# Order of the late f1 projections and the first attention tiles on the tensor engine

A Trainium2 kernel in raw Bass, reviewed for correctness before it was run.

## The reference

~~~python
import numpy as np
import jax
import jax.numpy as jnp
def _softmax(x, axis=-1):
    return jax.nn.softmax(x, axis=axis)
def _gelu(x):
    return jax.nn.gelu(x, approximate=True)
def _silu(x):
    return jax.nn.silu(x)
def _sigmoid(x):
    return jax.nn.sigmoid(x)
def _layernorm(x, axis=-1, eps=1e-05):
    m = jnp.mean(x, axis=axis, keepdims=True)
    v = jnp.var(x, axis=axis, keepdims=True)
    return (x - m) / jnp.sqrt(v + eps)
def _scatter_add(tgt, idx, src, axis=0):
    return tgt.at[idx].add(src)
def _segment_sum(src, seg, n):
    return jax.ops.segment_sum(src, seg, n)
kernel_name = 'mk_adj_resnorm_d4_adj_r2_817e0f'
def setup_inputs(seed: int=0):
    np.random.seed(seed)
    _w = jnp.asarray
    def _rec_inputs():
        import jax
        import jax.numpy as jnp
        _gk = jax.random.key(seed)
        x = -0.001003 + 1 * jax.random.normal(jax.random.fold_in(_gk, 1), (2048, 256), jnp.float32)
        _w = (1.0 + jnp.arange(2048, dtype=jnp.float32)) ** (-0.5)
        _w = _w / _w.mean()
        _pij = jnp.clip(0.0078125 * _w[:, None] * _w[None, :], 0.0, 1.0)
        _a = jax.random.uniform(jax.random.fold_in(_gk, 2), (2048, 2048)) < _pij
        _a = jnp.logical_or(_a, jnp.eye(2048, dtype=bool))
        _af = _a.astype(jnp.float32)
        adj = _af
        return (x, adj)
    x, adj = _rec_inputs()
    def _L0_gnn_setup():
        import jax, jax.numpy as jnp
        import numpy as np
        N, F, H = (1536, 256, 4)
        D = F // H
        ALPHA = 0.5
        EPS = 1e-06
        def _batchnorm(x, gamma, beta):
            m = jnp.mean(x, axis=0)
            v = jnp.var(x, axis=0)
            return (x - m) * jax.lax.rsqrt(v + EPS) * gamma + beta
        def _masked_softmax(scores, mask):
            s = jnp.where(mask, scores, -jnp.inf)
            att = jax.nn.softmax(s, axis=-1)
            return jnp.where(mask, att, 0.0)
        def _mlp_block(x, Wm, bm, g, b):
            h = jax.nn.elu(x @ Wm.T + bm) + x
            return _batchnorm(h, g, b)
        key = jax.random.key(seed)
        ks = jax.random.split(key, 12)
        X = jax.random.normal(ks[0], (N, F), dtype=jnp.float32)
        eye = jnp.eye(N, dtype=jnp.float32)
        local = (jax.random.uniform(ks[1], (N, N)) < 32.0 / N).astype(jnp.float32)
        local = jnp.clip(local + eye, 0.0, 1.0)
        longr = (jax.random.uniform(ks[2], (N, N)) < 16.0 / N).astype(jnp.float32)
        longr = jnp.clip(longr + eye, 0.0, 1.0)
        W = jax.random.normal(ks[3], (H, D, D), dtype=jnp.float32) * 0.1
        V = jax.random.normal(ks[4], (H, 2, D, 1), dtype=jnp.float32) * 0.1
        return {'X': X, 'local_pattern': local, 'long_range_pattern': longr, 'W': W, 'V': V, 'enc_bn_gamma': jnp.ones((F,), jnp.float32), 'enc_bn_beta': jnp.zeros((F,), jnp.float32), 'enc_mlp_W': jax.random.normal(ks[5], (F, F), dtype=jnp.float32) * 0.02, 'enc_mlp_b': jnp.zeros((F,), jnp.float32), 'enc_mlp_bn_gamma': jnp.ones((F,), jnp.float32), 'enc_mlp_bn_beta': jnp.zeros((F,), jnp.float32), 'dec_mlp_W': jax.random.normal(ks[6], (F, F), dtype=jnp.float32) * 0.02, 'dec_mlp_b': jnp.zeros((F,), jnp.float32), 'dec_mlp_bn_gamma': jnp.ones((F,), jnp.float32), 'dec_mlp_bn_beta': jnp.zeros((F,), jnp.float32)}
    _L0_gnn_all = _L0_gnn_setup()
    _L0_gnn_in = {k: v for k, v in _L0_gnn_all.items() if k in ('W', 'V', 'enc_bn_gamma', 'enc_bn_beta', 'enc_mlp_W', 'enc_mlp_b', 'enc_mlp_bn_gamma', 'enc_mlp_bn_beta', 'dec_mlp_W', 'dec_mlp_b', 'dec_mlp_bn_gamma', 'dec_mlp_bn_beta')}
    del _L0_gnn_all
    def _L1_gnn_setup():
        import jax, jax.numpy as jnp
        import numpy as np
        N = 4096
        DIN = 256
        DOUT = 256
        key = jax.random.key(seed)
        k1, k2, k3 = jax.random.split(key, 3)
        H_in = jax.random.normal(k1, (N, DIN), dtype=jnp.float32)
        u = jax.random.uniform(k2, (N, N), dtype=jnp.float32)
        upper = (u < 0.005).astype(jnp.float32)
        upper = jnp.triu(upper, k=1)
        A = upper + upper.T
        limit = np.sqrt(6.0 / (DIN + DOUT)).astype(np.float32)
        W = jax.random.uniform(k3, (DIN, DOUT), dtype=jnp.float32, minval=-limit, maxval=limit)
        return {'H_in': H_in, 'A': A, 'W': W}
    _L1_gnn_all = _L1_gnn_setup()
    _L1_gnn_in = {k: v for k, v in _L1_gnn_all.items() if k in ('W',)}
    del _L1_gnn_all
    def _L2_gnn_setup():
        import jax, jax.numpy as jnp
        import numpy as np
        N = 4096
        DIM_IN = 256
        DIM_Q = 256
        DIM_K = 256
        key = jax.random.key(seed)
        ks = jax.random.split(key, 9)
        s = 0.02
        return {'x': jax.random.normal(ks[0], (N, DIM_IN), dtype=jnp.float32), 'adj_matrix': jax.random.normal(ks[1], (N, N), dtype=jnp.float32), 'spatial_matrix': jax.random.normal(ks[2], (N, N), dtype=jnp.float32), 'Wq': jax.random.normal(ks[3], (DIM_IN, DIM_Q), dtype=jnp.float32) * s, 'bq': jax.random.normal(ks[4], (DIM_Q,), dtype=jnp.float32) * s, 'Wk': jax.random.normal(ks[5], (DIM_IN, DIM_K), dtype=jnp.float32) * s, 'bk': jax.random.normal(ks[6], (DIM_K,), dtype=jnp.float32) * s, 'Wv': jax.random.normal(ks[7], (DIM_IN, DIM_K), dtype=jnp.float32) * s, 'bv': jax.random.normal(ks[8], (DIM_K,), dtype=jnp.float32) * s}
    _L2_gnn_all = _L2_gnn_setup()
    _L2_gnn_in = {k: v for k, v in _L2_gnn_all.items() if k in ('Wq', 'bq', 'Wk', 'bk', 'Wv', 'bv')}
    del _L2_gnn_all
    def _L3_gnn_setup():
        import jax, jax.numpy as jnp
        import numpy as np
        EPS = 1e-08
        key = jax.random.key(seed)
        k1, k2, k3, k4 = jax.random.split(key, 4)
        N, IN, OUT = (4096, 256, 256)
        x = jax.random.normal(k1, (N, IN), dtype=jnp.float32)
        adj = jax.random.uniform(k2, (N, N), dtype=jnp.float32)
        W = jax.random.normal(k3, (OUT, IN), dtype=jnp.float32) * (1.0 / np.sqrt(IN))
        b = jax.random.normal(k4, (OUT,), dtype=jnp.float32) * 0.01
        return {'x': x, 'adj': adj, 'W': W, 'b': b}
    _L3_gnn_all = _L3_gnn_setup()
    _L3_gnn_in = {k: v for k, v in _L3_gnn_all.items() if k in ('W', 'b')}
    del _L3_gnn_all
    return {'x': x, 'adj': adj, 'L0_gnn_W': _L0_gnn_in['W'], 'L0_gnn_V': _L0_gnn_in['V'], 'L0_gnn_enc_bn_gamma': _L0_gnn_in['enc_bn_gamma'], 'L0_gnn_enc_bn_beta': _L0_gnn_in['enc_bn_beta'], 'L0_gnn_enc_mlp_W': _L0_gnn_in['enc_mlp_W'], 'L0_gnn_enc_mlp_b': _L0_gnn_in['enc_mlp_b'], 'L0_gnn_enc_mlp_bn_gamma': _L0_gnn_in['enc_mlp_bn_gamma'], 'L0_gnn_enc_mlp_bn_beta': _L0_gnn_in['enc_mlp_bn_beta'], 'L0_gnn_dec_mlp_W': _L0_gnn_in['dec_mlp_W'], 'L0_gnn_dec_mlp_b': _L0_gnn_in['dec_mlp_b'], 'L0_gnn_dec_mlp_bn_gamma': _L0_gnn_in['dec_mlp_bn_gamma'], 'L0_gnn_dec_mlp_bn_beta': _L0_gnn_in['dec_mlp_bn_beta'], 'L1_gnn_W': _L1_gnn_in['W'], 'L2_gnn_Wq': _L2_gnn_in['Wq'], 'L2_gnn_bq': _L2_gnn_in['bq'], 'L2_gnn_Wk': _L2_gnn_in['Wk'], 'L2_gnn_bk': _L2_gnn_in['bk'], 'L2_gnn_Wv': _L2_gnn_in['Wv'], 'L2_gnn_bv': _L2_gnn_in['bv'], 'L3_gnn_W': _L3_gnn_in['W'], 'L3_gnn_b': _L3_gnn_in['b']}
def reference(x, adj, L0_gnn_W, L0_gnn_V, L0_gnn_enc_bn_gamma, L0_gnn_enc_bn_beta, L0_gnn_enc_mlp_W, L0_gnn_enc_mlp_b, L0_gnn_enc_mlp_bn_gamma, L0_gnn_enc_mlp_bn_beta, L0_gnn_dec_mlp_W, L0_gnn_dec_mlp_b, L0_gnn_dec_mlp_bn_gamma, L0_gnn_dec_mlp_bn_beta, L1_gnn_W, L2_gnn_Wq, L2_gnn_bq, L2_gnn_Wk, L2_gnn_bk, L2_gnn_Wv, L2_gnn_bv, L3_gnn_W, L3_gnn_b):
    import jax
    import jax.numpy as jnp
    def _L0_gnn_ref(X, local_pattern, long_range_pattern, W, V, enc_bn_gamma, enc_bn_beta, enc_mlp_W, enc_mlp_b, enc_mlp_bn_gamma, enc_mlp_bn_beta, dec_mlp_W, dec_mlp_b, dec_mlp_bn_gamma, dec_mlp_bn_beta):
        import jax, jax.numpy as jnp
        import numpy as np
        N, F, H = (1536, 256, 4)
        D = F // H
        ALPHA = 0.5
        EPS = 1e-06
        def _batchnorm(x, gamma, beta):
            m = jnp.mean(x, axis=0)
            v = jnp.var(x, axis=0)
            return (x - m) * jax.lax.rsqrt(v + EPS) * gamma + beta
        def _masked_softmax(scores, mask):
            s = jnp.where(mask, scores, -jnp.inf)
            att = jax.nn.softmax(s, axis=-1)
            return jnp.where(mask, att, 0.0)
        def _mlp_block(x, Wm, bm, g, b):
            h = jax.nn.elu(x @ Wm.T + bm) + x
            return _batchnorm(h, g, b)
        n = X.shape[0]
        Xh = X.reshape(n, H, D).transpose(1, 0, 2)
        Xw = jnp.einsum('hnd,hde->hne', Xh, W)
        f1 = jnp.einsum('hnd,hd->hn', Xw, V[:, 0, :, 0])
        f2 = jnp.einsum('hnd,hd->hn', Xw, V[:, 1, :, 0])
        sig = jax.nn.sigmoid(f1[:, :, None] + f2[:, None, :])
        lmask = (local_pattern != 0)[None]
        gmask = (long_range_pattern != 0)[None]
        local_att = _masked_softmax(local_pattern[None] * sig, lmask)
        long_att = _masked_softmax(long_range_pattern[None] * sig, gmask)
        att = ALPHA * long_att + (1.0 - ALPHA) * local_att
        Xa = jnp.einsum('hij,hjd->hid', att, Xw)
        Xc = Xa.transpose(1, 0, 2).reshape(n, F)
        Xn = _batchnorm(Xc, enc_bn_gamma, enc_bn_beta)
        emb = _mlp_block(Xn, enc_mlp_W, enc_mlp_b, enc_mlp_bn_gamma, enc_mlp_bn_beta)
        Yh = emb.reshape(n, H, D).transpose(1, 0, 2)
        Y = jnp.einsum('hij,hjd->hid', att, Yh)
        Y = jnp.einsum('hnd,hed->hne', Y, W)
        Yc = Y.transpose(1, 0, 2).reshape(n, F)
        Yc = jax.nn.elu(Yc)
        out = _mlp_block(Yc, dec_mlp_W, dec_mlp_b, dec_mlp_bn_gamma, dec_mlp_bn_beta)
        return out
    def _L1_gnn_ref(H_in, A, W):
        import jax, jax.numpy as jnp
        import numpy as np
        N = 4096
        DIN = 256
        DOUT = 256
        A_ = A + jnp.eye(A.shape[0], dtype=A.dtype)
        d_inv_sqrt = jax.lax.rsqrt(A_.sum(axis=1))
        A_norm = A_ * d_inv_sqrt[:, None] * d_inv_sqrt[None, :]
        H_out = jnp.matmul(jnp.matmul(A_norm, H_in), W)
        return jax.nn.relu(H_out)
    def _L2_gnn_ref(x, adj_matrix, spatial_matrix, Wq, bq, Wk, bk, Wv, bv):
        import jax, jax.numpy as jnp
        import numpy as np
        N = 4096
        DIM_IN = 256
        DIM_Q = 256
        DIM_K = 256
        query = x @ Wq + bq
        key = x @ Wk + bk
        value = x @ Wv + bv
        scale = 1.0 / jnp.sqrt(jnp.asarray(query.shape[-1], dtype=query.dtype))
        a = query @ key.T * scale
        a = a + adj_matrix + spatial_matrix
        attn = jax.nn.softmax(a, axis=-1)
        return attn @ value
    def _L3_gnn_ref(x, adj, W, b):
        import jax, jax.numpy as jnp
        import numpy as np
        EPS = 1e-08
        deg = adj.sum(axis=1)
        dis = (deg + EPS) ** (-0.5)
        a_norm = dis[:, None] * adj * dis[None, :]
        h = a_norm @ x
        return h @ W.T + b
    x = _layernorm(x + _L0_gnn_ref(x, adj, adj, L0_gnn_W, L0_gnn_V, L0_gnn_enc_bn_gamma, L0_gnn_enc_bn_beta, L0_gnn_enc_mlp_W, L0_gnn_enc_mlp_b, L0_gnn_enc_mlp_bn_gamma, L0_gnn_enc_mlp_bn_beta, L0_gnn_dec_mlp_W, L0_gnn_dec_mlp_b, L0_gnn_dec_mlp_bn_gamma, L0_gnn_dec_mlp_bn_beta), axis=-1)
    x = _layernorm(x + _L1_gnn_ref(x, adj, L1_gnn_W), axis=-1)
    x = _layernorm(x + _L2_gnn_ref(x, adj, adj, L2_gnn_Wq, L2_gnn_bq, L2_gnn_Wk, L2_gnn_bk, L2_gnn_Wv, L2_gnn_bv), axis=-1)
    x = _layernorm(x + _L3_gnn_ref(x, adj, L3_gnn_W, L3_gnn_b), axis=-1)
    return x
_drawn_inputs = setup_inputs
def setup_inputs(seed=0):
    import zlib
    import numpy as np
    out = dict(_drawn_inputs(seed))
    spreads = {'L0_gnn_enc_bn_gamma': (1.0, 0.2),
     'L0_gnn_enc_bn_beta': (0.0, 2.0),
     'L0_gnn_enc_mlp_b': (0.0, 0.8),
     'L0_gnn_enc_mlp_bn_gamma': (1.0, 0.2),
     'L0_gnn_enc_mlp_bn_beta': (0.0, 0.423),
     'L0_gnn_dec_mlp_b': (0.0, 0.706),
     'L0_gnn_dec_mlp_bn_gamma': (1.0, 0.2),
     'L0_gnn_dec_mlp_bn_beta': (0.0, 0.1)}
    factors = {'L2_gnn_Wq': 8.0, 'L2_gnn_bq': 8.0, 'L2_gnn_Wk': 8.0, 'L2_gnn_bk': 64.0, 'L3_gnn_b': 6.589}
    for name, (base, spread) in spreads.items():
        noise = np.random.default_rng([zlib.crc32(name.encode()), seed]).standard_normal(out[name].shape)
        drawn = base * np.exp(spread * noise) if base else spread * noise
        out[name] = jnp.asarray(drawn.astype(out[name].dtype))
    for name, factor in factors.items():
        out[name] = (out[name] * factor).astype(out[name].dtype)
    return out
~~~

## The kernel before

This version passed the check below.

Parts that the change does not touch are left out, as marked.

~~~python
from contextlib import ExitStack
import concourse.bass as bass
from concourse import mybir
ACT = mybir.ActivationFunctionType
ALU = mybir.AluOpType
AX = mybir.AxisListType
F32 = mybir.dt.float32
BF16 = mybir.dt.bfloat16
P = 128
N = 2048
F = 256
H = 4
D = F // H
NB = N // P
FB = F // P
CH = 512
NC = N // CH
BPC = CH // P
EPS_BN = 1e-6
EPS_LN = 1e-5
EPS_DEG = 1e-8
MOVING = 96
GB = BPC
NG = NB // GB
TINY = 1e-30
PER_BANK = 6
HEAD_BANKS = 3
W_ENC, W_DEC, W_L1, W_Q, W_K, W_V, W_L3 = range(7)
G_ENC, B_ENC, BIAS_ENC, G_ENC2, B_ENC2, BIAS_DEC, G_DEC, B_DEC, BIAS_Q, BIAS_K = range(10)
def gnn_stack(nc, x, xT, adjT, wbd, wtbd, v0rep, v1, weights, params, rows, out):
    with ExitStack() as ctx:
        def sb(name, shape, dt=F32):
            return ctx.enter_context(nc.sbuf_tensor(name, shape, dt))
        def sem(name):
            return ctx.enter_context(nc.semaphore(name))
# ... lines 36 to 104 left out
        ps = ctx.enter_context(nc.psum_tensor("ps", [P, 8, CH], F32))
# ... lines 106 to 158 left out
        PAIR = 2 * NB
        PASS = 2 * PAIR
# ... lines 161 to 520 left out
                                          ALU.subtract, ALU.mult)
                ins.then_inc(ln_done, 1)
            def cut_scale(cut, ln, g, rem):
                v.wait_ge(ln_done, g + (NG * ln + 1))
                v.tensor_tensor(rem, x_now[:, bass.ds(GB * g, GB), :],
                                dinv[:, cut, bass.ds(g, 1), :].rearrange("p a b -> p (a b)").unsqueeze(2).broadcast_to([P, GB, F]),
                                ALU.mult).then_inc(cut_rest[0], 1)
            def cut_less(cut, g, s, rem):
                v.wait_ge(part_ready[s - 1], g + (NG * cut + 1))
                v.tensor_tensor(rem, rem, parts[cut][s - 1][:, bass.ds(GB * g, GB), :], ALU.subtract).then_inc(cut_rest[s], 1)
            for t in range(NG + 4):
                if t < NG:
                    v.wait_ge(full["l0"], 2 * t + 2)
                    for b in range(GB):
                        o = (b % 2) * F
                        ins = v.bn_stats(ln_st[:, t % 2, b, :], ps[:, 2 * t + b // 2, o:o + F])
                    ins.then_inc(ln_stats, 1)
                    ln_measure(0, t, t % 2)
                if 0 <= t - 1 < NG:
                    cut_scale(0, 0, t - 1, rest[0][:, (t - 1) * GB:t * GB, :])
                if t < NG:
                    v.wait_ge(ln_rstd, t + 1)
                    v.scalar_tensor_tensor(ln_shift[:, t % 2, :], ln_mv[:, t % 2, :, 0], -1.0, ln_rs[:, t % 2, :],
                                           ALU.mult, ALU.mult).then_inc(ln_shift_ready, 1)
                for s in (1, 2):
                    g = t - 1 - s
                    if 0 <= g < NG:
                        cut_less(0, g, s, rest[0][:, g * GB:(g + 1) * GB, :])
            def gcn_tail(layer, ln):
                with v.Fori(0, NG) as g:
                    for t in range(GB):
                        z = ps[:, 2 + t // 2:3 + t // 2, (t % 2) * F:(t % 2) * F + F]
                        row = nodes[:, bass.ds(GB * g + t, 1), :]
                        d = dinv[:, layer, bass.ds(g, 1), t]
                        if t % 2 == 0:
                            v.wait_ge(full["z"], 2 * g + (8 * layer + t // 2 + 3))
                        if layer:
                            ins = v.scalar_tensor_tensor(row, z, d, row_s[:, 1:2, :], ALU.mult, ALU.add)
                        else:
                            ins = v.tensor_scalar(row, z, d, 0.0, ALU.mult, ALU.max)
                        if t % 2:
                            ins.then_inc(kept["z"], 1)
                    v.wait_ge(kept["z"], 2 * g + (8 * layer + 2 + 2))
                    rows_g = x_now[:, bass.ds(GB * g, GB), :]
                    v.tensor_tensor(rows_g, rows_g, nodes[:, bass.ds(GB * g, GB), :], ALU.add).then_inc(z_added, 1)
                    wait_apart(z_added, g + (NG * layer + 1))
                    for t in range(GB):
                        ins = v.bn_stats(ln_st[:, 0:1, t, :], x_now[:, bass.ds(GB * g + t, 1), :])
                    ins.then_inc(ln_stats, 1)
                    ln_measure(ln, g, 0)
                    ln_apply(ln, g, 0)
            gcn_tail(0, 1)
            self_loops(ALU.subtract)
            for k in range(16):
                i, c = divmod(k % 8, FB)
                dst = (feat_2 if k < 8 else feat_3)[:, c, i * CH:(i + 1) * CH]
                bank = chunk_bank(i) + c
                v.wait_ge(full["qk"], k + 1)
                if k < 8:
                    ins = v.tensor_scalar(dst, ps[:, bank, :], par[:, BIAS_Q, c:c + 1], 1.0 / 16, ALU.add, ALU.mult)
                else:
                    ins = v.tensor_scalar(dst, ps[:, bank, :], par[:, BIAS_K, c:c + 1], None, ALU.add)
                ins.then_inc(kept["qk"], 1)
            def keep_values(k):
                v.wait_ge(full["v"], k + 1)
                v.tensor_tensor(nodes[:, 2 * k:2 * k + 2, :], ps[:, 4 + k % 4, :].rearrange("p (b f) -> p b f", b=2),
                                row_s[:, 0:1, :].broadcast_to([P, 2, F]), ALU.add).then_inc(kept["v"], 1)
            def row_max(ib, b):
                v.wait_ge(s_full, ib + 1)
                v.tensor_reduce(neg_max[:, b:b + 1], ps[:, 0:4, :], AX.XY, ALU.max, negate=True).then_inc(max_ready, 1)
            def tail(ib, b):
                for q, bank in ((1, 5), (3, 4)):
                    v.wait_ge(t_full, 4 * ib + (q + 1))
                    v.tensor_copy(prob_t[:, b, q * BPC:(q + 1) * BPC, :],
                                  ps[:, bank, :].rearrange("p (k i) -> p k i", k=BPC)).then_inc(t_dve, 1)
            def finish(ib, t):
                v.wait_ge(p_ready, ib + 1)
                v.reciprocal(row_inv[:, bass.ds(ib, 1)], row_sum[:, bass.ds(ib, 1)]).then_inc(inv_ready, 1)
                v.wait_ge(o_full, ib + 1)
                v.wait_ge(inv_ready, ib + 1)
                v.scalar_tensor_tensor(x_now[:, bass.ds(ib, 1), :], ps[:, 7:8, 0:F], row_inv[:, bass.ds(ib, 1)],
                                       x_now[:, bass.ds(ib, 1), :], ALU.mult, ALU.add).then_inc(o_kept, 1)
                wait_apart(o_kept, ib + 1)
                ins = v.bn_stats(ln_st[:, 0:1, t, :], x_now[:, bass.ds(ib, 1), :])
                if t == GB - 1:
                    ins.then_inc(ln_stats, 1)
            def attend_group(g):
                for t in range(GB):
                    tail(GB * g + t, t % 2)
                    if not (isinstance(g, int) and t == GB - 1):
                        row_max(GB * g + (t + 1), (t + 1) % 2)
                    finish(GB * g + t, t)
                ln_measure(2, g, 0)
                ln_apply(2, g, 0)
                cut_scale(1, 2, g, rest[1])
                for s in range(3):
                    if s:
                        cut_less(1, g, s, rest[1])
                    v.wait_ge(cut_rest[s], g + (NG + 1))
                    v.tensor_copy(parts[1][s][:, bass.ds(GB * g, GB), :], rest[1]).then_inc(part_ready[s], 1)
            for k in range(4):
                keep_values(k)
            row_max(0, 0)
            for k in range(4, 8):
                keep_values(k)
            with v.Fori(0, NG - 1) as g:
                attend_group(g)
            attend_group(NG - 1)
            gcn_tail(1, 3)
        @block.tensor
        def _(pe):
            def feature_product(st, w, src, first=lambda k: None):
                for i in range(NC):
                    for e in range(FB):
                        k = i * FB + e
                        first(k)
                        for f in range(FB):
                            mm = pe.matmul(ps[:, k, :], w_all[:, w, f, e * P:(e + 1) * P],
                                           src[:, f, i * CH:(i + 1) * CH], start=f == 0, stop=f == FB - 1)
                        mm.then_inc(full[st], 1)
            def heads_to_features(st, ps_no):
                for c in range(FB):
                    for i in range(NC):
                        k = c * NC + i
                        pe.wait_ge(acc_kept, 4 * ps_no + (3 if k < HEAD_BANKS else 4))
                        if ps_no and k >= 6:
                            pe.wait_ge(kept["deg"], 2)
                        for t in range(BPC):
                            mm = pe.transpose(ps[:, k, t * P:(t + 1) * P],
                                              nodes[:, i * BPC + t, c * P:(c + 1) * P], ident[:])
                        mm.then_inc(full[st], 1)
            def to_nodes(st, src, first=lambda k: None):
                for k in range(8):
                    first(k)
                    for b in (2 * k, 2 * k + 1):
                        for c in range(FB):
                            mm = pe.transpose(ps[:, k, (b % 2) * F + c * P:(b % 2) * F + (c + 1) * P],
                                              src[:, c, b * P:(b + 1) * P], ident[:])
                    mm.then_inc(full[st], 1)
            pe.wait_ge(in_h, 64)
            for h in range(H):
                mm = pe.matmul(ps[:, 7, h * P:(h + 1) * P], wtbd_s[:, h // 2, :], v0_s[:, h, :], start=True, stop=True)
            mm.then_inc(full["wv"], 1)
            for c in range(FB):
                mm = pe.matmul(ps[:, 6, 2 * c:2 * c + 2], wtbd_s[:, c, :], v1_s[:, c, :], start=True, stop=True)
            mm.then_inc(full["wv"], 1)
            pe.wait_ge(in_x, 32)
            def f1_chunk(h, i, bank):
                pe.matmul(ps[:, bank, :], wv0_s[:, h, :], x_t[:, h // 2, i * CH:(i + 1) * CH],
                          start=True, stop=True).then_inc(full["f1"], 1)
            def xw_block(b):
                if b > 4:
                    pe.wait_ge(kept["xw"], b - 3)
                elif b:
                    pe.wait_ge(kept["f1"], b % 4 + 1)
                for c in range(FB):
                    mm = pe.matmul(ps[:, xw_bank(b), c * (P + 2):(c + 1) * (P + 2)], x_t[:, c, b * P:(b + 1) * P],
                                   wbd_x[:, c, :], start=True, stop=True)
                mm.then_inc(full["xw"], 1)
            pe.wait_ge(kept["wv"], 2)
            xw_block(0)
            for i in range(NC):
                f1_chunk(0, i, i)
            pe.wait_ge(kept["xw"], 1)
            for i in range(NC):
                f1_chunk(1, i, 4 + i)
            for b in range(1, NB):
                xw_block(b)
            def attend(ps_no, pair):
                wid = D + 1
                g0 = PASS * ps_no + PAIR * pair
                def open_banks(banks):
                    for b in banks:
                        pe.matmul(ps[:, b, :], zeros_b[:, 0:P], zeros_b[:], start=True, stop=True, skip_group_check=True)
                def tile(m, k):
                    pe.wait_ge(mov_ready, 4 * m + (g0 + k + 1))
                    for b in range(NB):
                        if b % (NB // 2) == 0:
                            pe.wait_ge(mask_done, 8 * m + (2 * (g0 + k) + b // (NB // 2) + 1))
                        o = (b % PER_BANK) * wid
                        mm = pe.matmul(ps[:, HEAD_BANKS * (k % 2) + b // PER_BANK, o:o + MOVING],
                                       att[:, k, b * P:(b + 1) * P], mov_s[:, k, :],
                                       start=False, stop=True, skip_group_check=True)
                    mm.then_inc(att_free, 1)
                def degrees(m):
                    for u in range(2):
                        for t in range(2):
                            mm = pe.matmul(ps[:, 6 + t, :], ones_b[:],
                                           adj_t[:, bass.ds(2 * m + u, 1), (2 * pair + t) * CH:(2 * pair + t + 1) * CH],
                                           start=False, stop=True, skip_group_check=True)
                    mm.then_inc(full["deg"], 1)
                for k in range(4):
                    if not g0 and k == 0:
                        pe.wait_ge(kept["xw"], NB)
                    if not g0 and k == 1:
                        pe.wait_ge(kept["f1"], 2 * NC)
                    if k < 2:
                        if g0:
                            pe.wait_ge(acc_kept, 2 * (2 * ps_no + pair - 1) + k + 1)
                        open_banks(range(HEAD_BANKS * k, HEAD_BANKS * (k + 1)))
                    tile(0, k)
                    if not g0:
                        for n in (2 * k, 2 * k + 1):
                            if k:
                                pe.wait_ge(f1_late, n - 1)
                            f1_chunk(2 + n // NC, n % NC, 6 + n % 2)
                if ps_no:
                    if pair:
                        pe.wait_ge(kept["deg"], 1)
                    open_banks((6, 7))
                    degrees(0)
                with pe.Fori(1, NB // 2) as m:
                    for k in range(4):
                        tile(m, k)
                    if ps_no:
                        degrees(m)
            pe.wait_ge(consts, 6)
            attend(0, 0)
            attend(0, 1)
            heads_to_features("xcT", 0)
            pe.wait_ge(in_w, 64)
            pe.wait_ge(kept["xcT"], 8)
            feature_product("enc", W_ENC, feat_1, first=lambda k: pe.wait_ge(bn_done, 2 * (k // 4) + 2))
            def emb_ready(k):
                pe.wait_ge(bn_done, 4 + 2 * (k // 4) + 2)
                pe.wait_ge(kept["enc"], k + 1)
            to_nodes("emb", feat_2, first=emb_ready)
            pe.wait_ge(kept["emb"], 8)
            attend(1, 0)
            attend(1, 1)
            heads_to_features("yT", 1)
            for c in range(FB):
                for i in range(NC):
                    pe.wait_ge(kept["yT"], c * NC + i + 1)
                    pe.matmul(ps[:, c * NC + i, :], wtbd_s[:, c, :], feat_1[:, c, i * CH:(i + 1) * CH],
                              start=True, stop=True).then_inc(full["yw"], 1)
            def dec_ready(k):
                pe.wait_ge(kept["yw"], k + 1)
                pe.wait_ge(elu_done, 8 + NC + k // FB + 1)
            feature_product("dec", W_DEC, feat_2, first=dec_ready)
            for k in range(8):
                pe.wait_ge(kept["dec"], k + 1)
                pe.matmul(ps[:, k, :], ident[:], x_now[:, 2 * k:2 * k + 2, :], start=True, stop=False,
                          skip_group_check=True)
            for k in range(8):
                pe.wait_ge(bn_done, 8 + 2 * (k // 4) + 2)
                for b in (2 * k, 2 * k + 1):
                    for c in range(FB):
                        o = (b % 2) * F + c * P
                        mm = pe.matmul(ps[:, k, o:o + P], feat_1[:, c, b * P:(b + 1) * P], ident[:],
                                       start=False, stop=True, skip_group_check=True)
                mm.then_inc(full["l0"], 1)
            def gcn(layer, w):
                def ax_part(m, c, s, j):
                    return pe.matmul(ps[:, c, :], parts[layer][s][:, j, c * P:(c + 1) * P],
                                     adj_t[:, j, bass.ds(m * CH, CH)], start=s == 0 and j == 0,
                                     stop=j == NB - 1 and s == 2, skip_group_check=True)
                def ax(m, c):
                    pe.wait_ge(kept["ax"], FB * m + (8 * layer + c + 1))
                    for s in range(3):
                        for j in range(NB):
                            mm = ax_part(m, c, s, j)
                    mm.then_inc(full["ax"], 1)
                def z(m):
                    pe.wait_ge(kept["ax"], FB * m + (8 * layer + 2 + 2))
                    for k in range(2):
                        pe.wait_ge(kept["z"], 2 * m + (8 * layer + k + 1))
                        for b in (2 * k, 2 * k + 1):
                            for f in range(FB):
                                mm = pe.matmul(ps[:, 2 + k, (b % 2) * F:(b % 2) * F + F], ax_chunk[:, f, b * P:(b + 1) * P],
                                               w_all[:, w, f, :], start=f == 0, stop=f == FB - 1)
                        mm.then_inc(full["z"], 1)
                pe.wait_ge(kept["ax"], 8 * layer + 2)
                for g in range(NG):
                    for s in range(3):
                        pe.wait_ge(part_ready[s], NG * layer + g + 1)
                        for c in range(FB):
                            for j in range(g * GB, (g + 1) * GB):
                                mm = ax_part(0, c, s, j)
                            if g == NG - 1 and s == 2:
                                mm.then_inc(full["ax"], 1)
                with pe.Fori(0, NC - 1) as m:
                    ax(m + 1, 0)
                    z(m)
                    ax(m + 1, 1)
                z(NC - 1)
            pe.wait_ge(ln_done, 1)
            pe.wait_ge(loops_set, 2)
            gcn(0, W_L1)
            def x2_chunk(i):
                pe.wait_ge(ln_done, NG + i + 1)
                for c in range(FB):
                    for t in range(BPC):
                        mm = pe.transpose(ps[:, chunk_bank(i) + c, t * P:(t + 1) * P],
                                          x_now[:, i * BPC + t, c * P:(c + 1) * P], ident[:])
                    mm.then_inc(full["x2T"], 1)
            def qk_chunk(w, i, first):
                for e in range(FB):
                    first(i * FB + e)
                    for f in range(FB):
                        mm = pe.matmul(ps[:, chunk_bank(i) + e, :], w_all[:, w, f, e * P:(e + 1) * P],
                                       feat_1[:, f, i * CH:(i + 1) * CH], start=f == 0, stop=f == FB - 1)
                    mm.then_inc(full["qk"], 1)
            def value_blocks(ks):
                for k in ks:
                    if k < 4:
                        pe.wait_ge(kept["qk"], 8 + k + 1)
                    else:
                        pe.wait_ge(kept["v"], k - 3)
                    for b in (2 * k, 2 * k + 1):
                        for f in range(FB):
                            mm = pe.matmul(ps[:, 4 + k % 4, (b % 2) * F:(b % 2) * F + F], feat_1[:, f, b * P:(b + 1) * P],
                                           w_all[:, W_V, f, :], start=f == 0, stop=f == FB - 1)
                    mm.then_inc(full["v"], 1)
            for i in range(NC - 1):
                x2_chunk(i)
            for i in range(NC - 1):
                qk_chunk(W_Q, i, lambda k: pe.wait_ge(kept["x2T"], FB * (k // FB + 1)))
            x2_chunk(NC - 1)
            qk_chunk(W_Q, NC - 1, lambda k: pe.wait_ge(kept["x2T"], 8))
            for i in range(NC):
                qk_chunk(W_K, i, lambda k: pe.wait_ge(kept["qk"], k + 1))
            def scores(ib, b, free):
                pe.wait_ge(q_ready, ib + 1)
                if free:
                    pe.wait_ge(p_ready, ib)
                for jc in range(NC):
                    for f in range(FB):
                        pe.matmul(ps[:, jc, :], q_blk[:, b, f, :], feat_3[:, f, jc * CH:(jc + 1) * CH],
                                  start=f == 0, stop=False, skip_group_check=True)
                    for t in range(BPC):
                        mm = pe.matmul(ps[:, jc, t * P:(t + 1) * P], adj_t[:, jc * BPC + t, bass.ds(ib * P, P)],
                                       two_b[:], start=False, stop=True, skip_group_check=True)
                mm.then_inc(s_full, 1)
            def values(ib, b, first=False):
                pe.wait_ge(p_ready, ib + 1)
                for q, bank in enumerate((4, 5, 6, 4)):
                    if q == 3:
                        pe.wait_ge(t_act, 2 * ib + 1)
                    elif not first:
                        if q == 1:
                            pe.wait_ge(t_dve, 2 * ib - 1)
                        elif q == 0:
                            pe.wait_ge(t_dve, 2 * ib)
                        else:
                            pe.wait_ge(t_act, 2 * ib)
                    for t in range(BPC):
                        j = q * BPC + t
                        mm = pe.transpose(ps[:, bank, t * P:(t + 1) * P], prob[:, b, j * P:(j + 1) * P], ident[:])
                    mm.then_inc(t_full, 1)
                if not first:
                    pe.wait_ge(o_kept, ib)
                for q in range(NC):
                    pe.wait_ge(t_act if q % 2 == 0 else t_dve, 2 * ib + (q // 2 + 1))
                    for t in range(BPC):
                        j = q * BPC + t
                        mm = pe.matmul(ps[:, 7, 0:F], prob_t[:, b, j, :], nodes[:, j, :],
                                       start=j == 0, stop=j == NB - 1)
                mm.then_inc(o_full, 1)
            value_blocks(range(4))
            pe.wait_ge(kept["qk"], 16)
            pe.wait_ge(loops_set, 4)
            scores(0, 0, False)
            value_blocks(range(4, 8))
            scores(1, 1, True)
            pe.wait_ge(kept["v"], 8)
            values(0, 0, first=True)
            with pe.Fori(0, NB // 2 - 1) as m:
                scores(2 * m + 2, 0, True)
                values(2 * m + 1, 1)
                scores(2 * m + 3, 1, True)
                values(2 * m + 2, 0)
            values(NB - 1, 1)
            pe.wait_ge(o_kept, NB)
            gcn(1, W_L3)
def kernel(x, adj, L0_gnn_W, L0_gnn_V, L0_gnn_enc_bn_gamma, L0_gnn_enc_bn_beta, L0_gnn_enc_mlp_W,
           L0_gnn_enc_mlp_b, L0_gnn_enc_mlp_bn_gamma, L0_gnn_enc_mlp_bn_beta, L0_gnn_dec_mlp_W,
           L0_gnn_dec_mlp_b, L0_gnn_dec_mlp_bn_gamma, L0_gnn_dec_mlp_bn_beta, L1_gnn_W,
           L2_gnn_Wq, L2_gnn_bq, L2_gnn_Wk, L2_gnn_bk, L2_gnn_Wv, L2_gnn_bv, L3_gnn_W, L3_gnn_b):
    import numpy as np
    import concourse.bacc as bacc
    from concourse.bass_utils import run_bass_kernel_spmd
    W, V = np.asarray(L0_gnn_W), np.asarray(L0_gnn_V)
    wbd = np.zeros((FB, P, P), W.dtype)
    wtbd = np.zeros((FB, P, P), W.dtype)
    v0rep = np.zeros((H, P, P), V.dtype)
    v1 = np.zeros((FB, P, 2), V.dtype)
    for h in range(H):
        c, r = divmod(h, 2)
        rows = slice(r * D, (r + 1) * D)
        wbd[c, rows, rows] = W[h]
        wtbd[c, rows, rows] = W[h].T
        v0rep[h, rows, :] = V[h, 0]
        v1[c, rows, r] = V[h, 1, :, 0]
    def blocks(w):
        return np.asarray(w).reshape(FB, P, F).transpose(1, 0, 2)
    weights = np.stack([blocks(np.asarray(L0_gnn_enc_mlp_W).T), blocks(np.asarray(L0_gnn_dec_mlp_W).T),
                        blocks(L1_gnn_W), blocks(L2_gnn_Wq), blocks(L2_gnn_Wk), blocks(L2_gnn_Wv),
                        blocks(np.asarray(L3_gnn_W).T)], axis=1)
    params = np.stack([np.asarray(a).reshape(FB, P).T for a in (
        L0_gnn_enc_bn_gamma, L0_gnn_enc_bn_beta, L0_gnn_enc_mlp_b, L0_gnn_enc_mlp_bn_gamma,
        L0_gnn_enc_mlp_bn_beta, L0_gnn_dec_mlp_b, L0_gnn_dec_mlp_bn_gamma, L0_gnn_dec_mlp_bn_beta,
        L2_gnn_bq, L2_gnn_bk)], axis=1)
    rows = np.stack([np.broadcast_to(np.asarray(a), (P, F)) for a in (L2_gnn_bv, L3_gnn_b)], axis=1)
    x, adj = np.asarray(x), np.asarray(adj)
    arrays = {k: np.ascontiguousarray(a) for k, a in dict(
        x=x, xT=x.T, adjT=adj.T, wbd=wbd, wtbd=wtbd, v0rep=v0rep, v1=v1, weights=weights,
        params=params, rows=rows).items()}
    nc = bacc.Bacc("TRN2", target_bir_lowering=False, num_devices=1)
    aps = {k: nc.dram_tensor("in_" + k, a.shape, mybir.dt.from_np(a.dtype), kind="ExternalInput").ap()
           for k, a in arrays.items()}
    out = nc.dram_tensor("out", (N, F), F32, kind="ExternalOutput").ap()
# ... lines 933 to 936 left out
~~~

## The change

At the start of the first attention pass, the tensor engine still has to project f1 for heads 2 and 3, eight 512-column chunks that alternate between PSUM banks 6 and 7. The change issues each pair of chunks ahead of the attention tile of the same step instead of behind it. The projections depend on neither the mask nor the exponentials, so they can fill the time in which the engine would wait for `mask_done`. Banks, semaphores and arithmetic stay as they were.

~~~diff
--- before.py
+++ after.py
@@ -717,14 +717,14 @@
                     if k < 2:
                         if g0:
                             pe.wait_ge(acc_kept, 2 * (2 * ps_no + pair - 1) + k + 1)
                         open_banks(range(HEAD_BANKS * k, HEAD_BANKS * (k + 1)))
-                    tile(0, k)
                     if not g0:
                         for n in (2 * k, 2 * k + 1):
                             if k:
                                 pe.wait_ge(f1_late, n - 1)
                             f1_chunk(2 + n // NC, n % NC, 6 + n % 2)
+                    tile(0, k)
                 if ps_no:
                     if pair:
                         pe.wait_ge(kept["deg"], 1)
                     open_banks((6, 7))
~~~

## The check

The check is the build for the chip, then a run in the instruction-level simulator with its race detector on. The run must end, and the outputs must be finite and agree with the reference within bounds. The ways it can end:

A. it passes
B. a data race: two accesses to the same memory (SBUF, PSUM or DRAM) that nothing orders, a PSUM bank conflict among them
C. a semaphore race: a wait that different increments can meet, or an increment or clear that is not ordered with a wait and can change what the wait sees
D. deadlock or hang: instructions wait on each other for ever, whether the build finds the cycle, the simulator stops, or the run times out
E. NaN or inf turns up in an output or on the way
F. wrong values: finite, but they differ from the reference by more than the check allows
G. a read of memory that was never written or still holds another tile's data, or an access out of bounds
H. the build refuses the kernel: no space, an operand or instruction that the hardware rules do not allow, or a check of the builder such as low-precision accumulation
I. the chip stops the program with an error

## The review, before the run

Only the tensor engine's order inside `attend(0, 0)` changes, under `if not g0`. The engines that empty f1 and xw lie in the omitted lines, so orderings there must be inferred from the waits on the tensor side.

**Banks 6 and 7 at k = 0 (least trust).**
- The prologue runs `f1_chunk(1, i, 4 + i)`, so chunks 2 and 3 of head 1 land in banks 6 and 7. They are the seventh and eighth f1 chunks and are released by `kept["f1"]` at 7 and 8.
- The next writers of these banks are `f1_chunk(2, 0, 6)` and `f1_chunk(2, 1, 7)`. At k = 0 they have no wait of their own, because `if k:` skips `f1_late`.
- Before them the tensor engine has waited for `kept["f1"]` only up to 4. That comes from `pe.wait_ge(kept["f1"], b % 4 + 1)`, which gives 2, 3, 4, 1 for b = 1..4. It has also waited for `kept["xw"]` at 16.
- The wait for `kept["f1"]` at `2 * NC` = 8 stands at k = 1, after both writes.
- In the old order `tile(0, 0)` came first. Its waits for `mov_ready` ≥ 1 and `mask_done` ≥ 1 and then 2 could carry the missing order: mask 0 follows the exponential, which can follow the copies of all eight f1 chunks. The new order removes that chain.
- What is left is `kept["xw"]` ≥ 16. It protects the old f1 contents only if the xw copies follow the head 1 f1 copies, on the same engine or through a wait.
- The explicit wait for 8 at k = 1 suggests the author did not count on that. So does a separate `f1_late` in place of `kept["f1"]` counted past 8. A split with f1 on one engine and xw on another fits this code.
- Under that split, a matmul writes bank 6 or 7 while another engine may still read it, and nothing orders the two. The Trainium skill's PSUM page calls a tensor-engine write against a read in one bank and quadrant a collision.

**Later f1 chunks.** For n = 2..7 the wait `f1_late` ≥ n − 1 covers chunk n − 2 in the same bank. The bank alternation and the counts are unchanged.

**Deadlock.**
- The tensor engine now needs `f1_late` 1 and 2 before `tile(0, 1)`, 3 and 4 before `tile(0, 2)`, and 5 and 6 before `tile(0, 3)`.
- The first four attention tiles have their own `att[:, k]` slots, so their masks need no `att_free`.
- If the copy of step k's chunks follows mask k + L, the wait before `tile(0, k)` depends on mask k − 1 + L. That mask reuses the slot of tile k + L − 5, which has already been issued for L < 5.
- A lag of five tiles would close a cycle. This is unlikely, though the hidden stream cannot be read.

**Banks 0..5.** `open_banks` for 0..2 still follows `kept["xw"]` ≥ 16, and for 3..5 it still follows `kept["f1"]` ≥ 8. The f1 chunks touch only 6 and 7, so their `start=True` cannot clear the accumulators' written bits.

**Counts.** `full["f1"]` still ends at 16, in the same chunk order. `att_free` still rises once per tile. No semaphore gains a second incrementer.

**Operands and numerics.** `wv0_s` and `x_t` were ready in the prologue. Shapes, dtypes and sums do not change. In simulated time the head 1 copies may well finish before the sixteenth xw copy, so the values could come out right. The race detector asks for an order, not for luck.

**Other passes.** For `g0 != 0` the moved block is skipped, so the instruction stream is identical.

Chances: A 0.25, B 0.58, C 0.03, D 0.09, E 0.01, F 0.02, G 0.01, H 0.005, I 0.005.

Forecast: B

## The result

The version failed with a data race.

~~~text
PsumBankConflict: PSUM bank conflict (core 0): PE WRITE(ps) and the earlier Activation READ(ps) both use PSUM bank 6, partitions 0-31, and nothing orders them: the earlier instruction is Activation instruction #10 and engine PE is only synchronized with Activation instructions through #6. Two engines may not access one 2048-byte PSUM bank within the same 32-partition quadrant at the same time, reads included and whether or not their bytes overlap (here partitions 0-127 on Activation and 0-127 on PE): the bank is one single-ported RAM per partition and the hardware does not arbitrate. On trn2 the NEFF runs to completion and NRT reports TRAINIUM_NC_ERROR_TYPE_PSUM_COLLISION (NRT_EXEC_COMPLETED_WITH_ERR, code 1004), a colliding read can return corrupted data and a colliding Activation or DVE write is mostly dropped; measured for every pairing of a PE write, an Activation read or write and a DVE read or write in one block, clean across quadrants and across banks. Order the two with a semaphore wait, or put them on different banks. (neuron-cc's scheduler fences such pairs, in a pass concourse does not run; Tile serializes the accesses to each PSUM bank.)
Prior Instruction I-506 : ACT Activation wait:S[full_f1]>=7 out=[dt.float32@f1_all_set+3072:[[8192, 128], [1, 512]]] in=[dt.float32@ps_set+3072:[[4096, 128], [1, 512]], 0, 1, 0] func=ActivationFunctionType.Copy  update:S[kept_f1]++1
Current Instruction I-2408 :  PE Matmult out=[dt.float32@ps_set+3072:[[4096, 128], [1, 512]]] in=[dt.float32@x_now_set+2048:[[4096, 128], [1, 512]], dt.float32@wv0_s_set+256:[[512, 128], [1, 128]]] start_tensor_calc=True stop_tensor_calc=True tile_size=(128, 128) tile_position=(0, 0)  update:S[full_f1]++1
~~~

## The repair

A later version passed the same check. Against the failing version:

~~~diff
--- before.py
+++ after.py
@@ -706,19 +706,18 @@
                     for u in range(2):
                         for t in range(2):
                             mm = pe.matmul(ps[:, 6 + t, :], ones_b[:],
                                            adj_t[:, bass.ds(2 * m + u, 1), (2 * pair + t) * CH:(2 * pair + t + 1) * CH],
                                            start=False, stop=True, skip_group_check=True)
                     mm.then_inc(full["deg"], 1)
                 for k in range(4):
                     if not g0 and k == 0:
                         pe.wait_ge(kept["xw"], NB)
-                    if not g0 and k == 1:
                         pe.wait_ge(kept["f1"], 2 * NC)
                     if k < 2:
                         if g0:
                             pe.wait_ge(acc_kept, 2 * (2 * ps_no + pair - 1) + k + 1)
                         open_banks(range(HEAD_BANKS * k, HEAD_BANKS * (k + 1)))
                     if not g0:
                         for n in (2 * k, 2 * k + 1):
                             if k:
                                 pe.wait_ge(f1_late, n - 1)
~~~

## Why

**The two instructions.** The PE matmul in the message writes `ps_set+3072`. That is element 6 × 512, so bank 6. Its stationary operand is `wv0_s_set+256`, which is head 256 / 128 = 2. Its moving operand starts at 2048 in a row of 4096 elements, which is feature block 1, chunk 0. This is `f1_chunk(2, 0, 6)`, issued for n = 0 at k = 0.

The Activation instruction reads the same bank and waits for `S[full_f1]>=7`, so it copies the seventh f1 chunk. In the prologue, head 0 fills banks 0 to 3, and `f1_chunk(1, i, 4 + i)` puts head 1's chunk 2, the seventh, in bank 6. Its destination, 3072 = 2048 + 1024, agrees. The copy raises `kept_f1`.

**Why nothing orders them.** Before n = 0 the tensor engine has waited for `kept["f1"]` only through `pe.wait_ge(kept["f1"], b % 4 + 1)`, with values 2, 3, 4 and 1, never 7. Inside `attend(0, 0)` it then waits for `kept["xw"]` ≥ 16. The guard `if k:` skips `f1_late` for n = 0 and 1. The wait for `2 * NC` = 8 copies stands under `if not g0 and k == 1:`, one step too late. The message shows that `kept["xw"]` does not carry the order: PE is synchronized with Activation only through #6, and the copy is #10.

**Why the old order passed.** Between the same `kept["xw"]` wait and the first late chunk, the old code ran `tile(0, 0)`. With m = 0, g0 = 0 and k = 0, it waits for `mov_ready` ≥ 1 and for `mask_done` ≥ 1 and ≥ 2. These are the only waits that the change takes away from in front of n = 0. Since the old version passed, at least one of them carried the order on the seventh copy. Moving the tile behind the chunks removed that unstated protection.

The same count applies to n = 1. `f1_chunk(2, 1, 7)` overwrites the eighth chunk, which needs `kept["f1"]` ≥ 8. The tool stopped at the first conflict, so no message shows bank 7.

**The repair.** It deletes `if not g0 and k == 1:`, so `pe.wait_ge(kept["f1"], 2 * NC)` falls under `if not g0 and k == 0:`. All eight prologue copies, the seventh and eighth among them, must then finish before any late chunk is written. This is a real cure: the eight copies that the wait counts include the two reads that the first two late chunks endanger. For n ≥ 2 the existing `f1_late` waits continue to serve. The banks 3 to 5 that `open_banks` opens at k = 1 are still covered, now one step earlier. The new order of chunks and tile stays and passes, so the order as such was not at fault and closed no deadlock.

Lines that the repair leaves unchanged are the bank choice `6 + n % 2`, the `f1_late` counts, `open_banks`, and everything for `g0 != 0`.

**Not settled.** The evidence does not show which of `mov_ready` and `mask_done` carried the old order. It does not show how Activation numbers #6 and #10 map onto copies, beyond #10 being the copy that waits for 7.

## On a chip

It can do harm on a chip. The Trainium skill's PSUM page states that a TensorE write overlapping a ScalarE read in one bank and quadrant raises the collision error, ends the run with status 1004 and mostly returns wrong data to the reader. By the code, a matmul that lands before the copy would also replace head 1's f1 values with head 2's, without any overlap in time; whether either happens depends on timing, which no run above shows.

## The review in hindsight

The review named the fault, its place and its letter. The step that decided it was listing the last contents of banks 6 and 7 as f1 chunks seven and eight, then comparing this with the waits already made: "Before them the tensor engine has waited for `kept["f1"]` only up to 4." It also saw what the old order had supplied: "Its waits for `mov_ready` ≥ 1 and `mask_done` ≥ 1 and then 2 could carry the missing order".

The one open link was whether `kept["xw"]` ≥ 16 covered the f1 copies. The review marked it as an inference from the omitted streams and drew on the explicit wait for 8 at k = 1. The message confirms that this semaphore did not supply the order. It shows Activation making the seventh f1 copy.

The doubt about a deadlock through a long copy lag is answered by the repair, which keeps the new order and passes.

## What to carry to other kernels

When work is moved ahead of a block, list the waits inside that block and ask which buffers they were protecting besides the block's own. For each PSUM bank written earlier than before, find the last access, read or write, by each other engine, turn each into a semaphore count, and check that a wait for that count, or another wait that proves it was reached, stands in front of the write. Pay attention to guards such as `if k:` that skip the first trip, because the first trip must be ordered against the previous phase's readers instead. Where the needed wait already exists further down, a wait for the same count can be put in front of the moved work, and it must then be checked that waiting earlier closes no cycle.
